# A change to a kernel

A Trainium2 kernel in Tile for eight cores. Each change is traced through the code before it is run; then its result is given, and at the end why.

## The inputs

From the reference program:

~~~python
kernel_name = 'mk_adj_ffn_d1_adj_r2_b4e8ac'
~~~

The reference program's inputs, by name, type and shape, before any split over the cores:

~~~text
x: bfloat16 [128, 64, 128]
adj: bfloat16 [128, 64, 64]
L0_gnn_W_rel: bfloat16 [128, 128]
L0_gnn_b_rel: bfloat16 [128]
L0_gnn_W_root: bfloat16 [128, 128]
L0_gnn_ln_gamma: bfloat16 [128]
L0_gnn_ln_beta: bfloat16 [128]
L0_ffn_Wg: bfloat16 [8, 128]
L0_ffn_bg: bfloat16 [8]
L0_ffn_W1: bfloat16 [8, 512, 128]
L0_ffn_b1: bfloat16 [8, 512]
L0_ffn_W2: bfloat16 [8, 128, 512]
L0_ffn_b2: bfloat16 [8, 128]
~~~

## The kernel

This version passes the check below.

~~~python
from contextlib import ExitStack
from concourse import bass, mybir
from concourse.masks import make_identity
FP32 = mybir.dt.float32
BF16 = mybir.dt.bfloat16
ALU = mybir.AluOpType
ACTF = mybir.ActivationFunctionType
AX = mybir.AxisListType
P = 128
NT = 8
G = 4
TPG = 2
GT = TPG * P
E = 8
HC = 4
EPS = 1e-5
def input_shard_spec():
    ax = ("core_a", "core_b", "hbm")
    return {"x": (ax, None, None), "adj": (ax, None, None)}
def kernel(tc, ins, outs):
    nc = tc.nc
    with ExitStack() as ctx:
        ctx.enter_context(tc.manual_schedule())
        const = ctx.enter_context(tc.sbuf_pool(name="const", bufs=1))
        work = ctx.enter_context(tc.sbuf_pool(name="work", bufs=2))
        small = ctx.enter_context(tc.sbuf_pool(name="small", bufs=2))
        hpool = ctx.enter_context(tc.sbuf_pool(name="hpool", bufs=4))
        ps_up = ctx.enter_context(tc.psum_pool(name="ps_up", bufs=2))
        ps_acc = ctx.enter_context(tc.psum_pool(name="ps_acc", bufs=2))
        ps_m = ctx.enter_context(tc.psum_pool(name="ps_m", bufs=2))
        dram = ctx.enter_context(tc.tile_pool(name="dram", bufs=1, space=bass.MemoryType.DRAM))
        x_sb = const.tile([P, NT, P], BF16, name="x_sb")
        gb = const.tile([P, 2], BF16, name="gb")
        wcat = const.tile([P, 2, P], BF16, name="wcat")
        adj_sb = const.tile([P, NT, P], BF16, name="adj_sb")
        w1n = const.tile([P, E, HC, P], BF16, name="w1n")
        w2n = const.tile([P, E, P, HC], BF16, name="w2n")
        b1r = const.tile([E, P, HC], BF16, name="b1r")
        pad = const.tile([P, 4, P], BF16, name="pad")
        wg_sb = const.tile([E, P + 1], BF16, name="wg_sb")
        eps_t = const.tile([P, 2], FP32, name="eps_t")
        gbf = const.tile([P, 2], FP32, name="gbf")
        wgp = const.tile([P, 2, P], BF16, name="wgp")
        wgd = const.tile([E, P], FP32, name="wgd")
        wgT = const.tile([P, 2, E], BF16, name="wgT")
        ident = const.tile([P, P], BF16, name="ident")
        adjT = const.tile([P, NT, P], BF16, name="adjT")
        b1n = const.tile([P, HC, E], BF16, name="b1n")
        wT = const.tile([P, E, 2, HC, P], BF16, name="wT")
        zt_bufs = [const.tile([P, TPG, P], BF16, name=f"zb{k}") for k in range(2)]
        cc_bufs = [const.tile([P, TPG, P], BF16, name=f"cb{k}") for k in range(2)]
        xv = ins["x"][:, :, :].flatten().rearrange("(t p d) -> p t d", p=P, d=P)
        av = ins["adj"][:, :, :].rearrange("(t b) i j -> b i t j", b=2)
        w1v = ins["L0_ffn_W1"][:, :, :].rearrange("e (p c) d -> p e c d", c=HC)
        w2v = ins["L0_ffn_W2"][:, :, :].rearrange("e d (p c) -> d e p c", c=HC)
        make_identity(nc, ident[:])
        nc.vector.memset(adj_sb[:], 0.0)
        nc.vector.memset(pad[:], 0.0)
        nc.vector.memset(pad[0:1, 0, :], 1.0)
        nc.vector.memset(eps_t[:, 0:1], EPS)
        nc.vector.memset(eps_t[:, 1:2], EPS * EPS)
        nc.vector.memset(wgp[:], 0.0)
        for k in range(2):
            nc.vector.memset(zt_bufs[k][:], 1.0)
            nc.vector.memset(cc_bufs[k][:], 0.0)
        nc.sync.dma_start(out=x_sb[:, 0:2, :], in_=xv[:, 0:2, :])
        nc.scalar.dma_start(out=wcat[:, 0, :], in_=ins["L0_gnn_W_rel"][:, :])
        nc.scalar.dma_start(out=wcat[:, 1, :], in_=ins["L0_gnn_W_root"][:, :])
        nc.scalar.preload_act_table_set("natural_log_exp_and_others")
        nc.gpsimd.dma_start(out=gb[:, 0:1], in_=ins["L0_gnn_ln_gamma"][:].unsqueeze(1))
        nc.gpsimd.dma_start(out=gb[:, 1:2], in_=ins["L0_gnn_ln_beta"][:].unsqueeze(1))
        nc.gpsimd.dma_start(out=b1r[:], in_=ins["L0_ffn_b1"][:, :].rearrange("e (p c) -> e p c", c=HC))
        nc.sync.dma_start(out=adj_sb[0:64, :, 0:64], in_=av[0])
        nc.sync.dma_start(out=adj_sb[64:128, :, 64:128], in_=av[1])
        nc.sync.dma_start(out=w1n[:, 0:2], in_=w1v[:, 0:2])
        nc.sync.dma_start(out=w2n[:, 0:2], in_=w2v[:, 0:2])
        nc.sync.dma_start(out=x_sb[:, 2:4, :], in_=xv[:, 2:4, :])
        nc.gpsimd.dma_start(out=pad[0:1, 1, :], in_=ins["L0_gnn_b_rel"][:].unsqueeze(0))
        nc.gpsimd.dma_start(out=wg_sb[:, 0:P], in_=ins["L0_ffn_Wg"][:, :])
        nc.gpsimd.dma_start(out=wg_sb[:, P:P + 1], in_=ins["L0_ffn_bg"][:].unsqueeze(1))
        nc.sync.dma_start(out=w1n[:, 2:4], in_=w1v[:, 2:4])
        nc.sync.dma_start(out=w2n[:, 2:4], in_=w2v[:, 2:4])
        nc.sync.dma_start(out=w1n[:, 4:8], in_=w1v[:, 4:8])
        nc.sync.dma_start(out=w2n[:, 4:8], in_=w2v[:, 4:8])
        nc.sync.dma_start(out=x_sb[:, 4:NT, :], in_=xv[:, 4:NT, :])
        nc.sync.dma_start(out=pad[0:E, 2, :], in_=ins["L0_ffn_b2"][:, :])
        def prep_gate():
            nc.vector.tensor_scalar(out=wgd[:], in0=wg_sb[:, 0:P], scalar1=wg_sb[:, P - 1:P], scalar2=None,
                                    op0=ALU.subtract)
            nc.vector.tensor_copy(wgd[:, P - 1:P], wg_sb[:, P:P + 1])
            nc.vector.tensor_copy(wgp[0:E, 0, :], wgd[:])
            nc.vector.tensor_tensor(out=wgp[0:E, 1, :], in0=wgd[:], in1=wgp[0:E, 0, :], op=ALU.subtract)
            pwg = ps_acc.tile([P, 2, P], BF16, name="acc")
            nc.tensor.transpose(pwg[:, 0, :], wgp[:, 0, :], ident[:])
            nc.tensor.transpose(pwg[:, 1, :], wgp[:, 1, :], ident[:])
            nc.vector.tensor_copy(wgT[:], pwg[:, :, 0:E])
        def prep_adj(q, eng):
            pa = ps_acc.tile([P, 4, P], BF16, name="acc")
            for k in range(4):
                nc.tensor.transpose(pa[:, k, :], adj_sb[:, 4 * q + k, :], ident[:])
            if eng:
                nc.scalar.copy(adjT[:, 4 * q:4 * q + 4, :], pa[:])
            else:
                nc.vector.tensor_copy(adjT[:, 4 * q:4 * q + 4, :], pa[:])
        def prep_b1():
            pb = ps_acc.tile([P, HC, E], BF16, name="acc")
            for c in range(HC):
                nc.tensor.transpose(pb[:, c, :], b1r[:, :, c], ident[0:E, 0:E])
            nc.vector.tensor_copy(b1n[:], pb[:])
        w1p_t = {}
        pw_t = {}
        def prep_sub(e):
            w1p = work.tile([P, HC, P], BF16, name="w1p", bufs=3)
            w1p_t[e] = w1p
            nc.gpsimd.tensor_tensor(out=w1p[:, :, 0:P - 1], in0=w1n[:, e, :, 0:P - 1],
                                    in1=w1n[:, e, :, P - 1:P].to_broadcast([P, HC, P - 1]), op=ALU.subtract)
            nc.gpsimd.tensor_copy(w1p[:, :, P - 1:P], b1n[:, :, e].unsqueeze(2))
        def prep_w2(e):
            pw_t[e] = ps_up.tile([P, 2, HC, P], BF16, name="pup")
            for c in range(HC):
                nc.tensor.transpose(pw_t[e][:, 1, c, :], w2n[:, e, :, c], ident[:])
        def prep_w1(e, eng):
            for c in range(HC):
                nc.tensor.transpose(pw_t[e][:, 0, c, :], w1p_t[e][:, c, :], ident[:])
            if eng == 0:
                nc.vector.tensor_copy(wT[:, e], pw_t[e][:])
            else:
                nc.scalar.copy(wT[:, e], pw_t[e][:])
        def ln_stats(src, tag):
            st = small.tile([P, TPG, 6], FP32, name="st" + tag)
            mv = small.tile([P, TPG, 2], FP32, name="mv" + tag)
            for t in range(TPG):
                nc.vector.bn_stats(out=st[:, t, :], in_=src[:, t, :])
            for t in range(TPG):
                nc.vector.bn_aggr(out=mv[:, t, :], in_=st[:, t, :])
            return mv
        mine = const.tile([P, NT, P], BF16, name="mine")
        every = [const.tile([P, 8, TPG, P], BF16, name=f"every{g}") for g in range(G)]
        def front(g, res):
            early = nc.vector if g == 0 else nc.gpsimd
            xg = x_sb[:, TPG * g:TPG * (g + 1), :]
            mv = ln_stats(xg, "a")
            yield
            lnv = small.tile([P, 2, TPG], FP32, name="lnv")
            rr = small.tile([P, 2, TPG], FP32, name="rr")
            nc.scalar.activation(lnv[:, 1, :], mv[:, :, 1], ACTF.Ln, bias=eps_t[:, 1:2], scale=1.0 + EPS)
            nc.scalar.activation(rr[:, 1, :], lnv[:, 1, :], ACTF.Exp, scale=-0.5)
            nc.scalar.activation(lnv[:, 0, :], mv[:, :, 1], ACTF.Ln, bias=eps_t[:, 0:1], scale=1.0)
            nc.scalar.activation(rr[:, 0, :], lnv[:, 0, :], ACTF.Exp, scale=-0.5)
            yield
            hn = work.tile([P, TPG, P], BF16, name="hn")
            for t in range(TPG):
                nc.vector.tensor_scalar(out=hn[:, t, :], in0=xg[:, t, :], scalar1=mv[:, t, 0:1],
                                        scalar2=rr[:, 1, t:t + 1], op0=ALU.subtract, op1=ALU.mult)
            yield
            pt = ps_m.tile([P, TPG, P], BF16, name="pm")
            for t in range(TPG):
                nc.tensor.transpose(pt[:, t, :], hn[:, t, :], ident[:])
            yield
            hT = work.tile([P, TPG, P], BF16, name="hT")
            if g == 0:
                nc.vector.tensor_scalar(out=hT[:], in0=pt[:], scalar1=gbf[:, 0:1], scalar2=gbf[:, 1:2], op0=ALU.mult, op1=ALU.add)
            else:
                nc.scalar.activation(hT[:], pt[:], ACTF.Identity, bias=gbf[:, 1:2], scale=gbf[:, 0:1])
            ab = small.tile([P, 3, TPG], FP32, name="ab")
            early.tensor_scalar(out=ab[:, 0, :], in0=rr[:, 0, :], scalar1=1.0, scalar2=1.0, op0=ALU.mult, op1=ALU.add)
            early.tensor_tensor(out=ab[:, 1, :], in0=rr[:, 0, :], in1=mv[:, :, 0], op=ALU.mult)
            early.tensor_scalar(out=ab[:, 2, :], in0=ab[:, 1, :], scalar1=-1.0, scalar2=0.0, op0=ALU.mult, op1=ALU.add)
            s = work.tile([P, TPG, P], FP32, name="s")
            for t in range(TPG):
                early.tensor_scalar(out=s[:, t, :], in0=xg[:, t, :], scalar1=ab[:, 0, t:t + 1],
                                    scalar2=ab[:, 2, t:t + 1], op0=ALU.mult, op1=ALU.add)
            yield
            pu = ps_m.tile([P, TPG, P], FP32, name="pm")
            for t in range(TPG):
                nc.tensor.matmul(pu[:, t, :], lhsT=hT[:, t, :], rhs=wcat[:, 0, :], start=(t == 0), stop=(t == TPG - 1))
            pc = ps_m.tile([P, TPG, P], FP32, name="pm")
            for t in range(TPG):
                nc.tensor.matmul(pc[:, t, :], lhsT=hT[:, t, :], rhs=wcat[:, 1, :], start=(t == 0), stop=False)
            for t in range(TPG):
                nc.tensor.matmul(pc[:, t, :], lhsT=pad[:, 0, :], rhs=pad[:, 1, :], start=False, stop=False)
            yield
            u = work.tile([P, TPG, P], BF16, name="u")
            nc.scalar.copy(u[:], pu[:])
            yield
            for t in range(TPG):
                nc.tensor.matmul(pc[:, t, :], lhsT=adjT[:, TPG * g + t, :], rhs=u[:, t, :], start=False, stop=(t == TPG - 1))
            yield
            y = work.tile([P, TPG, P], FP32, name="y", bufs=4)
            nc.vector.scalar_tensor_tensor(out=y[:], in0=pc[:], scalar=0.0, in1=s[:], op0=ALU.max, op1=ALU.add)
            mv2 = ln_stats(y, "b")
            yield
            ln2 = small.tile([P, TPG], FP32, name="ln2")
            nc.scalar.activation(ln2[:], mv2[:, :, 1], ACTF.Ln, bias=eps_t[:, 0:1], scale=1.0)
            r2 = small.tile([P, TPG], FP32, name="r2")
            nc.scalar.activation(r2[:], ln2[:], ACTF.Exp, scale=-0.5)
            yield
            z = zt_bufs[g % 2]
            for t in range(TPG):
                nc.vector.tensor_scalar(out=z[:, t, 0:P - 1], in0=y[:, t, 0:P - 1], scalar1=mv2[:, t, 0:1],
                                        scalar2=r2[:, t:t + 1], op0=ALU.subtract, op1=ALU.mult)
            yield
            pz = ps_m.tile([P, TPG, P], BF16, name="pm")
            for t in range(TPG):
                nc.tensor.transpose(pz[:, t, :], z[:, t, :], ident[:])
            yield
            zT = work.tile([P, GT], BF16, name="zT")
            nc.scalar.copy(zT[:], pz[:].rearrange("p t q -> p (t q)"))
            res["zT"], res["y"] = zT, y
            yield
            pg = ps_m.tile([P, TPG, E], FP32, name="pm")
            for t in range(TPG):
                for k in range(2):
                    nc.tensor.matmul(pg[:, t, :], lhsT=zT[:, t * P:(t + 1) * P], rhs=wgT[:, k, :],
                                     start=(t == 0 and k == 0), stop=(t == TPG - 1 and k == 1))
            yield
            mx = small.tile([P, TPG, 8], FP32, name="mx")
            for t in range(TPG):
                nc.vector.max(out=mx[:, t, :], in_=pg[:, t, :])
            dd = small.tile([P, TPG, E], FP32, name="dd")
            nc.vector.tensor_tensor(out=dd[:], in0=pg[:], in1=mx[:, :, 0:1].to_broadcast([P, TPG, E]), op=ALU.subtract)
            mk = small.tile([P, TPG, E], FP32, name="mk")
            nc.vector.tensor_tensor(out=mk[:], in0=pg[:], in1=mx[:, :, 1:2].to_broadcast([P, TPG, E]), op=ALU.is_ge)
            yield
            ex = small.tile([P, TPG, E], FP32, name="ex")
            nc.scalar.activation(ex[:], dd[:], ACTF.Exp)
            yield
            em = small.tile([P, TPG, E], FP32, name="em")
            nc.vector.tensor_tensor(out=em[:], in0=ex[:], in1=mk[:], op=ALU.mult)
            sm = small.tile([P, TPG], FP32, name="sm")
            nc.vector.reduce_sum(out=sm[:], in_=em[:], axis=AX.X)
            rs = small.tile([P, TPG], FP32, name="rs")
            nc.vector.reciprocal(rs[:], sm[:])
            c = cc_bufs[g % 2]
            if g == 0:
                c32 = small.tile([P, TPG, E], FP32, name="c32")
                nc.vector.tensor_tensor(out=c32[:], in0=em[:], in1=rs[:].unsqueeze(2).to_broadcast([P, TPG, E]), op=ALU.mult)
                nc.vector.tensor_copy(c[:, :, 0:E], c32[:])
                res["c"] = c32
            else:
                nc.vector.tensor_tensor(out=c[:, :, 0:E], in0=em[:], in1=rs[:].unsqueeze(2).to_broadcast([P, TPG, E]), op=ALU.mult)
            yield
            pct = ps_m.tile([P, TPG, P], BF16, name="pm")
            for t in range(TPG):
                nc.tensor.transpose(pct[:, t, :], c[:, t, :], ident[:])
            yield
            cT = work.tile([P, GT], BF16, name="cT")
            nc.vector.tensor_copy(cT[:], pct[:].rearrange("p t q -> p (t q)"))
            res["cT"] = cT
            yield
            if g > 0:
                cd = dram.tile([E, GT], BF16, name=f"cd{g}")
                nc.sync.dma_start(out=cd[:], in_=cT[0:E, :])
                cbc = work.tile([P, E, GT], BF16, name="cbc")
                nc.sync.dma_start(out=cbc[:], in_=cd[:].partition_broadcast(P))
                res["cbc"] = cbc
                yield
        def scale_z(g, k):
            r = res[g]
            if k == 0:
                r["zc"] = work.tile([P, E, GT], BF16, name="zc")
            nc.vector.tensor_tensor(out=r["zc"][:, 2 * k:2 * k + 2, :], in0=r["zT"][:].unsqueeze(1).to_broadcast([P, 2, GT]),
                                    in1=r["cbc"][:, 2 * k:2 * k + 2, :], op=ALU.mult)
        def evac(on_act, pu):
            h = hpool.tile([P, HC, GT], BF16, name="h")
            if on_act:
                nc.scalar.activation(h[:], pu[:], ACTF.Relu)
            else:
                nc.vector.tensor_scalar(out=h[:], in0=pu[:], scalar1=0.0, scalar2=None, op0=ALU.max)
            return h
        def up(e, rhs, on_act):
            pu = ps_up.tile([P, HC, GT], FP32, name="pup")
            for c in range(HC):
                nc.tensor.matmul(pu[:, c, :], lhsT=wT[:, e, 0, c, :], rhs=rhs, start=True, stop=True)
            return evac(on_act, pu)
        def ffn0(r):
            hs = {}
            accs = work.tile([P, TPG, P], FP32, name="accs", bufs=1)
            def down(e):
                pd = ps_acc.tile([P, TPG, P], FP32, name="acc")
                for c in range(HC):
                    for t in range(TPG):
                        nc.tensor.matmul(pd[:, t, :], lhsT=hs[e][:, c, t * P:(t + 1) * P], rhs=wT[:, e, 1, c, :],
                                         start=(c == 0 and t == 0), stop=(c == HC - 1 and t == TPG - 1))
                prev = r["y"] if e == 0 else accs
                for t in range(TPG):
                    nc.vector.scalar_tensor_tensor(out=accs[:, t, :], in0=pd[:, t, :], scalar=r["c"][:, t, e:e + 1],
                                                   in1=prev[:, t, :], op0=ALU.mult, op1=ALU.add)
            for e in range(E):
                hs[e] = up(e, r["zT"][:], e in (0, 1, 3, 4, 6, 7))
                yield
                if e >= 2:
                    down(e - 2)
                    yield
            down(E - 2)
            yield
            down(E - 1)
            pb = ps_acc.tile([P, TPG, P], FP32, name="acc")
            for t in range(TPG):
                nc.tensor.matmul(pb[:, t, :], lhsT=r["cT"][:, t * P:(t + 1) * P], rhs=pad[:, 2, :], start=(t == 0), stop=(t == TPG - 1))
            nc.vector.tensor_tensor(out=mine[:, 0:TPG, :], in0=pb[:], in1=accs[:], op=ALU.add)
            yield
        def ffn(g, r):
            acc = ps_acc.tile([P, TPG, P], FP32, name="acc")
            zc = r["zc"]
            hs = {}
            def down(e, t):
                for c in range(HC):
                    nc.tensor.matmul(acc[:, t, :], lhsT=hs[e][:, c, t * P:(t + 1) * P], rhs=wT[:, e, 1, c, :],
                                     start=False, stop=(e == E - 1 and c == HC - 1 and t == TPG - 1))
            def fin(t0, t1):
                o = mine[:, TPG * g + t0:TPG * g + t1, :]
                nc.vector.tensor_tensor(out=o, in0=acc[:, t0:t1, :], in1=r["y"][:, t0:t1, :], op=ALU.add)
            for e in range(E):
                hs[e] = up(e, zc[:, e, :], e % 2 == 0)
                if e == 1:
                    for t in range(TPG):
                        nc.tensor.matmul(acc[:, t, :], lhsT=r["cT"][:, t * P:(t + 1) * P], rhs=pad[:, 2, :], start=(t == 0), stop=False)
                yield
                if e >= 2:
                    for t in range(TPG):
                        down(e - 2, t)
                    yield
            for e in (E - 2, E - 1):
                for t in range(TPG):
                    down(e, t)
                yield
            fin(0, TPG)
            yield
        def step(gen, n=1):
            for _ in range(n):
                if next(gen, "end") == "end":
                    return False
            return True
        res = [{} for _ in range(G)]
        f = [front(g, res[g]) for g in range(G)]
        step(f[0], 2)
        step(f[1], 1)
        nc.gpsimd.tensor_copy(gbf[:], gb[:])
        step(f[0], 1)
        step(f[1], 1)
        step(f[0], 1)
        prep_adj(0, 1)
        prep_b1()
        prep_sub(0)
        step(f[0], 1)
        step(f[1], 1)
        prep_w2(0)
        step(f[0], 1)
        step(f[1], 1)
        step(f[0], 1)
        prep_w2(1)
        step(f[1], 1)
        step(f[0], 1)
        prep_sub(1)
        prep_w1(0, 1)
        step(f[0], 1)
        step(f[1], 1)
        step(f[0], 1)
        step(f[1], 1)
        prep_gate()
        prep_w1(1, 1)
        step(f[0], 1)
        step(f[1], 1)
        prep_sub(2)
        prep_sub(3)
        step(f[0], 1)
        step(f[1], 1)
        step(f[0], 1)
        step(f[1], 1)
        step(f[0], 1)
        prep_w2(2)
        prep_w1(2, 0)
        step(f[0], 1)
        step(f[1], 1)
        step(f[0], 1)
        step(f[1], 1)
        prep_adj(1, 1)
        step(f[0], 1)
        step(f[1], 1)
        for e in range(4, E):
            prep_sub(e)
        ov = outs[0][:, :, :].flatten().rearrange("(r t p d) -> p r t d", r=8, t=NT, p=P)
        with tc.collective(replica_groups=[list(range(8))], shared_outs=[ev[:] for ev in every], sems=G) as cc:
            inc = [0] * G
            def send(g):
                inc[g] = cc.remote_dma_broadcast_einops(every[g][:], mine[:, TPG * g:TPG * (g + 1), :],
                                                        remote_sem=cc.sems[g], repeat="R p t d -> S p R t d")
            def store(g):
                cc.wait_inc(cc.sems[g], inc[g], acquire=[every[g][:]])
                for t in range(TPG):
                    eng = nc.scalar if (g == G - 1 and t == 1) else nc.sync
                    eng.dma_start(out=ov[:, :, TPG * g + t, :], in_=every[g][:, :, t, :])
            k = 0
            fg = ffn0(res[0])
            while step(fg):
                step(f[1] if k < 8 else f[2])
                if k == 3:
                    step(f[0], 2)
                if k in (0, 2, 4, 6, 8):
                    e = 3 + k // 2
                    prep_w2(e)
                    prep_w1(e, e % 2)
                k += 1
            step(f[1], 100)
            for g in range(1, G):
                for k in range(4):
                    scale_z(g, k)
                fg = ffn(g, res[g])
                k = 0
                while step(fg):
                    if g < 3:
                        if not step(f[2]):
                            step(f[3])
                    k += 1
                    if k == 2:
                        send(g - 1)
                    if k == 10:
                        store(g - 1)
                if g + 1 < G:
                    step(f[g + 1], 100)
            send(G - 1)
            store(G - 1)
~~~

## The check

Each version is built for the chip and then run in the instruction-level simulator with its race detector on. The run must end, and the outputs must be finite and agree with the reference within bounds. A version can fail by a data race, a semaphore race, a deadlock, NaN or inf, wrong values, a read of memory that it has not written, or a refusal by the build. The simulator fills memory that was never written with NaN and refuses most reads of bytes that still belong to an earlier tile. Tile gives a tile its slot at its first write; tiles of one tag take their slots in the order in which the code first writes them, while other ready work may be reordered; a deadlock over slots is found when the kernel is built.

## Change 1, to the kernel above

~~~diff
--- before.py
+++ after.py
@@ -24,7 +24,7 @@
         const = ctx.enter_context(tc.sbuf_pool(name="const", bufs=1))
         work = ctx.enter_context(tc.sbuf_pool(name="work", bufs=2))
         small = ctx.enter_context(tc.sbuf_pool(name="small", bufs=2))
-        hpool = ctx.enter_context(tc.sbuf_pool(name="hpool", bufs=4))
+        hpool = ctx.enter_context(tc.sbuf_pool(name="hpool", bufs=9))
         ps_up = ctx.enter_context(tc.psum_pool(name="ps_up", bufs=2))
         ps_acc = ctx.enter_context(tc.psum_pool(name="ps_acc", bufs=2))
         ps_m = ctx.enter_context(tc.psum_pool(name="ps_m", bufs=2))
@@ -47,39 +47,40 @@
         adjT = const.tile([P, NT, P], BF16, name="adjT")
         b1n = const.tile([P, HC, E], BF16, name="b1n")
         wT = const.tile([P, E, 2, HC, P], BF16, name="wT")
-        zt_bufs = [const.tile([P, TPG, P], BF16, name=f"zb{k}") for k in range(2)]
-        cc_bufs = [const.tile([P, TPG, P], BF16, name=f"cb{k}") for k in range(2)]
+        zt_bufs = [const.tile([P, 2 + 2 * (k == 2), P], BF16, name=f"zb{k}") for k in range(3)]
+        cc_bufs = [const.tile([P, 2 + 2 * (k == 2), P], BF16, name=f"cb{k}") for k in range(3)]
         xv = ins["x"][:, :, :].flatten().rearrange("(t p d) -> p t d", p=P, d=P)
         av = ins["adj"][:, :, :].rearrange("(t b) i j -> b i t j", b=2)
         w1v = ins["L0_ffn_W1"][:, :, :].rearrange("e (p c) d -> p e c d", c=HC)
         w2v = ins["L0_ffn_W2"][:, :, :].rearrange("e d (p c) -> d e p c", c=HC)
-        make_identity(nc, ident[:])
+        nc.sync.dma_start(out=x_sb[:, 0:2, :], in_=xv[:, 0:2, :])
+        nc.scalar.dma_start(out=x_sb[:, 2:4, :], in_=xv[:, 2:4, :])
+        nc.gpsimd.dma_start(out=wcat[:, 0, :], in_=ins["L0_gnn_W_rel"][:, :])
         nc.vector.memset(adj_sb[:], 0.0)
         nc.vector.memset(pad[:], 0.0)
         nc.vector.memset(pad[0:1, 0, :], 1.0)
         nc.vector.memset(eps_t[:, 0:1], EPS)
         nc.vector.memset(eps_t[:, 1:2], EPS * EPS)
         nc.vector.memset(wgp[:], 0.0)
-        for k in range(2):
+        for k in range(3):
             nc.vector.memset(zt_bufs[k][:], 1.0)
             nc.vector.memset(cc_bufs[k][:], 0.0)
-        nc.sync.dma_start(out=x_sb[:, 0:2, :], in_=xv[:, 0:2, :])
-        nc.scalar.dma_start(out=wcat[:, 0, :], in_=ins["L0_gnn_W_rel"][:, :])
-        nc.scalar.dma_start(out=wcat[:, 1, :], in_=ins["L0_gnn_W_root"][:, :])
+        nc.scalar.dma_start(out=w1n[:, 0:2], in_=w1v[:, 0:2])
         nc.scalar.preload_act_table_set("natural_log_exp_and_others")
+        nc.sync.dma_start(out=adj_sb[0:64, :, 0:64], in_=av[0])
+        nc.sync.dma_start(out=adj_sb[64:128, :, 64:128], in_=av[1])
+        make_identity(nc, ident[:])
         nc.gpsimd.dma_start(out=gb[:, 0:1], in_=ins["L0_gnn_ln_gamma"][:].unsqueeze(1))
         nc.gpsimd.dma_start(out=gb[:, 1:2], in_=ins["L0_gnn_ln_beta"][:].unsqueeze(1))
-        nc.gpsimd.dma_start(out=b1r[:], in_=ins["L0_ffn_b1"][:, :].rearrange("e (p c) -> e p c", c=HC))
-        nc.sync.dma_start(out=adj_sb[0:64, :, 0:64], in_=av[0])
-        nc.sync.dma_start(out=adj_sb[64:128, :, 64:128], in_=av[1])
-        nc.sync.dma_start(out=w1n[:, 0:2], in_=w1v[:, 0:2])
+        nc.gpsimd.dma_start(out=wcat[:, 1, :], in_=ins["L0_gnn_W_root"][:, :])
+        nc.gpsimd.tensor_copy(gbf[:], gb[:])
         nc.sync.dma_start(out=w2n[:, 0:2], in_=w2v[:, 0:2])
-        nc.sync.dma_start(out=x_sb[:, 2:4, :], in_=xv[:, 2:4, :])
-        nc.gpsimd.dma_start(out=pad[0:1, 1, :], in_=ins["L0_gnn_b_rel"][:].unsqueeze(0))
-        nc.gpsimd.dma_start(out=wg_sb[:, 0:P], in_=ins["L0_ffn_Wg"][:, :])
-        nc.gpsimd.dma_start(out=wg_sb[:, P:P + 1], in_=ins["L0_ffn_bg"][:].unsqueeze(1))
+        nc.sync.dma_start(out=b1r[:], in_=ins["L0_ffn_b1"][:, :].rearrange("e (p c) -> e p c", c=HC))
         nc.sync.dma_start(out=w1n[:, 2:4], in_=w1v[:, 2:4])
         nc.sync.dma_start(out=w2n[:, 2:4], in_=w2v[:, 2:4])
+        nc.sync.dma_start(out=pad[0:1, 1, :], in_=ins["L0_gnn_b_rel"][:].unsqueeze(0))
+        nc.sync.dma_start(out=wg_sb[:, 0:P], in_=ins["L0_ffn_Wg"][:, :])
+        nc.sync.dma_start(out=wg_sb[:, P:P + 1], in_=ins["L0_ffn_bg"][:].unsqueeze(1))
         nc.sync.dma_start(out=w1n[:, 4:8], in_=w1v[:, 4:8])
         nc.sync.dma_start(out=w2n[:, 4:8], in_=w2v[:, 4:8])
         nc.sync.dma_start(out=x_sb[:, 4:NT, :], in_=xv[:, 4:NT, :])
@@ -109,12 +110,12 @@
             nc.vector.tensor_copy(b1n[:], pb[:])
         w1p_t = {}
         pw_t = {}
-        def prep_sub(e):
+        def prep_sub(e, eng):
             w1p = work.tile([P, HC, P], BF16, name="w1p", bufs=3)
             w1p_t[e] = w1p
-            nc.gpsimd.tensor_tensor(out=w1p[:, :, 0:P - 1], in0=w1n[:, e, :, 0:P - 1],
+            eng.tensor_tensor(out=w1p[:, :, 0:P - 1], in0=w1n[:, e, :, 0:P - 1],
                                     in1=w1n[:, e, :, P - 1:P].to_broadcast([P, HC, P - 1]), op=ALU.subtract)
-            nc.gpsimd.tensor_copy(w1p[:, :, P - 1:P], b1n[:, :, e].unsqueeze(2))
+            eng.tensor_copy(w1p[:, :, P - 1:P], b1n[:, :, e].unsqueeze(2))
         def prep_w2(e):
             pw_t[e] = ps_up.tile([P, 2, HC, P], BF16, name="pup")
             for c in range(HC):
@@ -126,140 +127,161 @@
                 nc.vector.tensor_copy(wT[:, e], pw_t[e][:])
             else:
                 nc.scalar.copy(wT[:, e], pw_t[e][:])
-        def ln_stats(src, tag):
-            st = small.tile([P, TPG, 6], FP32, name="st" + tag)
-            mv = small.tile([P, TPG, 2], FP32, name="mv" + tag)
-            for t in range(TPG):
+        def ln_stats(src, n, tag):
+            st = small.tile([P, n, 6], FP32, name="st" + tag)
+            mv = small.tile([P, n, 2], FP32, name="mv" + tag)
+            for t in range(n):
                 nc.vector.bn_stats(out=st[:, t, :], in_=src[:, t, :])
-            for t in range(TPG):
+            for t in range(n):
                 nc.vector.bn_aggr(out=mv[:, t, :], in_=st[:, t, :])
             return mv
         mine = const.tile([P, NT, P], BF16, name="mine")
-        every = [const.tile([P, 8, TPG, P], BF16, name=f"every{g}") for g in range(G)]
-        def front(g, res):
-            early = nc.vector if g == 0 else nc.gpsimd
-            xg = x_sb[:, TPG * g:TPG * (g + 1), :]
-            mv = ln_stats(xg, "a")
-            yield
-            lnv = small.tile([P, 2, TPG], FP32, name="lnv")
-            rr = small.tile([P, 2, TPG], FP32, name="rr")
+        every = [const.tile([P, 8, 2 if g < 3 else 1, P], BF16, name=f"every{g}") for g in range(G + 1)]
+        def front(k, t0, n, res):
+            sfx = str(n)
+            early = nc.vector if k == 0 else nc.gpsimd
+            xg = x_sb[:, t0:t0 + n, :]
+            mv = ln_stats(xg, n, "a" + sfx)
+            yield
+            lnv = small.tile([P, 2, n], FP32, name="lnv" + sfx)
+            rr = small.tile([P, 2, n], FP32, name="rr" + sfx)
             nc.scalar.activation(lnv[:, 1, :], mv[:, :, 1], ACTF.Ln, bias=eps_t[:, 1:2], scale=1.0 + EPS)
             nc.scalar.activation(rr[:, 1, :], lnv[:, 1, :], ACTF.Exp, scale=-0.5)
             nc.scalar.activation(lnv[:, 0, :], mv[:, :, 1], ACTF.Ln, bias=eps_t[:, 0:1], scale=1.0)
             nc.scalar.activation(rr[:, 0, :], lnv[:, 0, :], ACTF.Exp, scale=-0.5)
             yield
-            hn = work.tile([P, TPG, P], BF16, name="hn")
-            for t in range(TPG):
-                nc.vector.tensor_scalar(out=hn[:, t, :], in0=xg[:, t, :], scalar1=mv[:, t, 0:1],
-                                        scalar2=rr[:, 1, t:t + 1], op0=ALU.subtract, op1=ALU.mult)
-            yield
-            pt = ps_m.tile([P, TPG, P], BF16, name="pm")
-            for t in range(TPG):
+            hn = work.tile([P, n, P], BF16, name="hn" + sfx)
+            if k == 2:
+                hb = small.tile([P, 2, n], FP32, name="hb" + sfx)
+                nc.gpsimd.tensor_tensor(out=hb[:, 0, :], in0=rr[:, 1, :], in1=mv[:, :, 0], op=ALU.mult)
+                nc.gpsimd.tensor_scalar(out=hb[:, 1, :], in0=hb[:, 0, :], scalar1=-1.0, scalar2=0.0, op0=ALU.mult, op1=ALU.add)
+            for t in range(n):
+                if k == 2:
+                    nc.gpsimd.tensor_scalar(out=hn[:, t, :], in0=xg[:, t, :], scalar1=rr[:, 1, t:t + 1],
+                                            scalar2=hb[:, 1, t:t + 1], op0=ALU.mult, op1=ALU.add)
+                else:
+                    nc.vector.tensor_scalar(out=hn[:, t, :], in0=xg[:, t, :], scalar1=mv[:, t, 0:1],
+                                            scalar2=rr[:, 1, t:t + 1], op0=ALU.subtract, op1=ALU.mult)
+            yield
+            pt = ps_m.tile([P, n, P], BF16, name="pm")
+            for t in range(n):
                 nc.tensor.transpose(pt[:, t, :], hn[:, t, :], ident[:])
             yield
-            hT = work.tile([P, TPG, P], BF16, name="hT")
-            if g == 0:
+            hT = work.tile([P, n, P], BF16, name="hT" + sfx)
+            if k == 0:
                 nc.vector.tensor_scalar(out=hT[:], in0=pt[:], scalar1=gbf[:, 0:1], scalar2=gbf[:, 1:2], op0=ALU.mult, op1=ALU.add)
             else:
                 nc.scalar.activation(hT[:], pt[:], ACTF.Identity, bias=gbf[:, 1:2], scale=gbf[:, 0:1])
-            ab = small.tile([P, 3, TPG], FP32, name="ab")
+            ab = small.tile([P, 3, n], FP32, name="ab" + sfx)
             early.tensor_scalar(out=ab[:, 0, :], in0=rr[:, 0, :], scalar1=1.0, scalar2=1.0, op0=ALU.mult, op1=ALU.add)
             early.tensor_tensor(out=ab[:, 1, :], in0=rr[:, 0, :], in1=mv[:, :, 0], op=ALU.mult)
             early.tensor_scalar(out=ab[:, 2, :], in0=ab[:, 1, :], scalar1=-1.0, scalar2=0.0, op0=ALU.mult, op1=ALU.add)
-            s = work.tile([P, TPG, P], FP32, name="s")
-            for t in range(TPG):
+            s = work.tile([P, n, P], FP32, name="s" + sfx)
+            for t in range(n):
                 early.tensor_scalar(out=s[:, t, :], in0=xg[:, t, :], scalar1=ab[:, 0, t:t + 1],
                                     scalar2=ab[:, 2, t:t + 1], op0=ALU.mult, op1=ALU.add)
             yield
-            pu = ps_m.tile([P, TPG, P], FP32, name="pm")
-            for t in range(TPG):
-                nc.tensor.matmul(pu[:, t, :], lhsT=hT[:, t, :], rhs=wcat[:, 0, :], start=(t == 0), stop=(t == TPG - 1))
-            pc = ps_m.tile([P, TPG, P], FP32, name="pm")
-            for t in range(TPG):
+            pu = ps_m.tile([P, n, P], FP32, name="pm")
+            for t in range(n):
+                nc.tensor.matmul(pu[:, t, :], lhsT=hT[:, t, :], rhs=wcat[:, 0, :], start=(t == 0), stop=(t == n - 1))
+            pc = ps_m.tile([P, n, P], FP32, name="pm")
+            for t in range(n):
                 nc.tensor.matmul(pc[:, t, :], lhsT=hT[:, t, :], rhs=wcat[:, 1, :], start=(t == 0), stop=False)
-            for t in range(TPG):
+            for t in range(n):
                 nc.tensor.matmul(pc[:, t, :], lhsT=pad[:, 0, :], rhs=pad[:, 1, :], start=False, stop=False)
             yield
-            u = work.tile([P, TPG, P], BF16, name="u")
+            u = work.tile([P, n, P], BF16, name="u" + sfx)
             nc.scalar.copy(u[:], pu[:])
             yield
-            for t in range(TPG):
-                nc.tensor.matmul(pc[:, t, :], lhsT=adjT[:, TPG * g + t, :], rhs=u[:, t, :], start=False, stop=(t == TPG - 1))
-            yield
-            y = work.tile([P, TPG, P], FP32, name="y", bufs=4)
+            for t in range(n):
+                nc.tensor.matmul(pc[:, t, :], lhsT=adjT[:, t0 + t, :], rhs=u[:, t, :], start=False, stop=(t == n - 1))
+            yield
+            y = work.tile([P, n, P], FP32, name="y" + sfx, bufs=2)
             nc.vector.scalar_tensor_tensor(out=y[:], in0=pc[:], scalar=0.0, in1=s[:], op0=ALU.max, op1=ALU.add)
-            mv2 = ln_stats(y, "b")
-            yield
-            ln2 = small.tile([P, TPG], FP32, name="ln2")
+            mv2 = ln_stats(y, n, "b" + sfx)
+            yield
+            ln2 = small.tile([P, n], FP32, name="ln2" + sfx)
             nc.scalar.activation(ln2[:], mv2[:, :, 1], ACTF.Ln, bias=eps_t[:, 0:1], scale=1.0)
-            r2 = small.tile([P, TPG], FP32, name="r2")
+            r2 = small.tile([P, n], FP32, name="r2" + sfx)
             nc.scalar.activation(r2[:], ln2[:], ACTF.Exp, scale=-0.5)
             yield
-            z = zt_bufs[g % 2]
-            for t in range(TPG):
-                nc.vector.tensor_scalar(out=z[:, t, 0:P - 1], in0=y[:, t, 0:P - 1], scalar1=mv2[:, t, 0:1],
-                                        scalar2=r2[:, t:t + 1], op0=ALU.subtract, op1=ALU.mult)
-            yield
-            pz = ps_m.tile([P, TPG, P], BF16, name="pm")
-            for t in range(TPG):
+            z = zt_bufs[k]
+            if k == 2:
+                zb = small.tile([P, 2, n], FP32, name="zb" + sfx)
+                nc.gpsimd.tensor_tensor(out=zb[:, 0, :], in0=r2[:], in1=mv2[:, :, 0], op=ALU.mult)
+                nc.gpsimd.tensor_scalar(out=zb[:, 1, :], in0=zb[:, 0, :], scalar1=-1.0, scalar2=0.0, op0=ALU.mult, op1=ALU.add)
+            for t in range(n):
+                if k == 2:
+                    nc.gpsimd.tensor_scalar(out=z[:, t, 0:P - 1], in0=y[:, t, 0:P - 1], scalar1=r2[:, t:t + 1],
+                                            scalar2=zb[:, 1, t:t + 1], op0=ALU.mult, op1=ALU.add)
+                else:
+                    nc.vector.tensor_scalar(out=z[:, t, 0:P - 1], in0=y[:, t, 0:P - 1], scalar1=mv2[:, t, 0:1],
+                                            scalar2=r2[:, t:t + 1], op0=ALU.subtract, op1=ALU.mult)
+            yield
+            pz = ps_m.tile([P, n, P], BF16, name="pm")
+            for t in range(n):
                 nc.tensor.transpose(pz[:, t, :], z[:, t, :], ident[:])
             yield
-            zT = work.tile([P, GT], BF16, name="zT")
+            zT = work.tile([P, n * P], BF16, name="zT" + sfx)
             nc.scalar.copy(zT[:], pz[:].rearrange("p t q -> p (t q)"))
-            res["zT"], res["y"] = zT, y
-            yield
-            pg = ps_m.tile([P, TPG, E], FP32, name="pm")
-            for t in range(TPG):
-                for k in range(2):
-                    nc.tensor.matmul(pg[:, t, :], lhsT=zT[:, t * P:(t + 1) * P], rhs=wgT[:, k, :],
-                                     start=(t == 0 and k == 0), stop=(t == TPG - 1 and k == 1))
-            yield
-            mx = small.tile([P, TPG, 8], FP32, name="mx")
-            for t in range(TPG):
+            for j in range(n // 2):
+                res[j]["zT"] = zT[:, j * GT:(j + 1) * GT]
+                res[j]["y"] = y[:, 2 * j:2 * j + 2, :]
+            yield
+            pg = ps_m.tile([P, n, E], FP32, name="pm")
+            for t in range(n):
+                for j in range(2):
+                    nc.tensor.matmul(pg[:, t, :], lhsT=zT[:, t * P:(t + 1) * P], rhs=wgT[:, j, :],
+                                     start=(t == 0 and j == 0), stop=(t == n - 1 and j == 1))
+            yield
+            mx = small.tile([P, n, 8], FP32, name="mx" + sfx)
+            for t in range(n):
                 nc.vector.max(out=mx[:, t, :], in_=pg[:, t, :])
-            dd = small.tile([P, TPG, E], FP32, name="dd")
-            nc.vector.tensor_tensor(out=dd[:], in0=pg[:], in1=mx[:, :, 0:1].to_broadcast([P, TPG, E]), op=ALU.subtract)
-            mk = small.tile([P, TPG, E], FP32, name="mk")
-            nc.vector.tensor_tensor(out=mk[:], in0=pg[:], in1=mx[:, :, 1:2].to_broadcast([P, TPG, E]), op=ALU.is_ge)
-            yield
-            ex = small.tile([P, TPG, E], FP32, name="ex")
+            dd = small.tile([P, n, E], FP32, name="dd" + sfx)
+            nc.vector.tensor_tensor(out=dd[:], in0=pg[:], in1=mx[:, :, 0:1].to_broadcast([P, n, E]), op=ALU.subtract)
+            mk = small.tile([P, n, E], FP32, name="mk" + sfx)
+            nc.vector.tensor_tensor(out=mk[:], in0=pg[:], in1=mx[:, :, 1:2].to_broadcast([P, n, E]), op=ALU.is_ge)
+            yield
+            ex = small.tile([P, n, E], FP32, name="ex" + sfx)
             nc.scalar.activation(ex[:], dd[:], ACTF.Exp)
             yield
-            em = small.tile([P, TPG, E], FP32, name="em")
+            em = small.tile([P, n, E], FP32, name="em" + sfx)
             nc.vector.tensor_tensor(out=em[:], in0=ex[:], in1=mk[:], op=ALU.mult)
-            sm = small.tile([P, TPG], FP32, name="sm")
+            sm = small.tile([P, n], FP32, name="sm" + sfx)
             nc.vector.reduce_sum(out=sm[:], in_=em[:], axis=AX.X)
-            rs = small.tile([P, TPG], FP32, name="rs")
+            rs = small.tile([P, n], FP32, name="rs" + sfx)
             nc.vector.reciprocal(rs[:], sm[:])
-            c = cc_bufs[g % 2]
-            if g == 0:
-                c32 = small.tile([P, TPG, E], FP32, name="c32")
-                nc.vector.tensor_tensor(out=c32[:], in0=em[:], in1=rs[:].unsqueeze(2).to_broadcast([P, TPG, E]), op=ALU.mult)
+            c = cc_bufs[k]
+            if k == 0:
+                c32 = small.tile([P, n, E], FP32, name="c32" + sfx)
+                nc.vector.tensor_tensor(out=c32[:], in0=em[:], in1=rs[:].unsqueeze(2).to_broadcast([P, n, E]), op=ALU.mult)
                 nc.vector.tensor_copy(c[:, :, 0:E], c32[:])
-                res["c"] = c32
-            else:
-                nc.vector.tensor_tensor(out=c[:, :, 0:E], in0=em[:], in1=rs[:].unsqueeze(2).to_broadcast([P, TPG, E]), op=ALU.mult)
-            yield
-            pct = ps_m.tile([P, TPG, P], BF16, name="pm")
-            for t in range(TPG):
+                res[0]["c"] = c32
+            else:
+                nc.vector.tensor_tensor(out=c[:, :, 0:E], in0=em[:], in1=rs[:].unsqueeze(2).to_broadcast([P, n, E]), op=ALU.mult)
+            yield
+            pct = ps_m.tile([P, n, P], BF16, name="pm")
+            for t in range(n):
                 nc.tensor.transpose(pct[:, t, :], c[:, t, :], ident[:])
             yield
-            cT = work.tile([P, GT], BF16, name="cT")
+            cT = work.tile([P, n * P], BF16, name="cT" + sfx)
             nc.vector.tensor_copy(cT[:], pct[:].rearrange("p t q -> p (t q)"))
-            res["cT"] = cT
-            yield
-            if g > 0:
-                cd = dram.tile([E, GT], BF16, name=f"cd{g}")
-                nc.sync.dma_start(out=cd[:], in_=cT[0:E, :])
-                cbc = work.tile([P, E, GT], BF16, name="cbc")
-                nc.sync.dma_start(out=cbc[:], in_=cd[:].partition_broadcast(P))
-                res["cbc"] = cbc
+            for j in range(n // 2):
+                res[j]["cT"] = cT[:, j * GT:(j + 1) * GT]
+            yield
+            if k > 0:
+                for j in range(n // 2):
+                    cd = dram.tile([E, GT], BF16, name=f"cd{k}{j}")
+                    nc.sync.dma_start(out=cd[:], in_=cT[0:E, j * GT:(j + 1) * GT])
+                    cbc = work.tile([P, E, GT], BF16, name="cbc", bufs=3)
+                    nc.sync.dma_start(out=cbc[:], in_=cd[:].partition_broadcast(P))
+                    res[j]["cbc"] = cbc
                 yield
         def scale_z(g, k):
             r = res[g]
             if k == 0:
                 r["zc"] = work.tile([P, E, GT], BF16, name="zc")
-            nc.vector.tensor_tensor(out=r["zc"][:, 2 * k:2 * k + 2, :], in0=r["zT"][:].unsqueeze(1).to_broadcast([P, 2, GT]),
+            nc.vector.tensor_tensor(out=r["zc"][:, 2 * k:2 * k + 2, :], in0=r["zT"].unsqueeze(1).to_broadcast([P, 2, GT]),
                                     in1=r["cbc"][:, 2 * k:2 * k + 2, :], op=ALU.mult)
         def evac(on_act, pu):
             h = hpool.tile([P, HC, GT], BF16, name="h")
@@ -287,7 +309,7 @@
                     nc.vector.scalar_tensor_tensor(out=accs[:, t, :], in0=pd[:, t, :], scalar=r["c"][:, t, e:e + 1],
                                                    in1=prev[:, t, :], op0=ALU.mult, op1=ALU.add)
             for e in range(E):
-                hs[e] = up(e, r["zT"][:], e in (0, 1, 3, 4, 6, 7))
+                hs[e] = up(e, r["zT"], e != 5)
                 yield
                 if e >= 2:
                     down(e - 2)
@@ -301,123 +323,139 @@
             nc.vector.tensor_tensor(out=mine[:, 0:TPG, :], in0=pb[:], in1=accs[:], op=ALU.add)
             yield
         def ffn(g, r):
-            acc = ps_acc.tile([P, TPG, P], FP32, name="acc")
+            last = g == G - 1
+            if last:
+                accs = [ps_acc.tile([P, 1, P], FP32, name="acc") for _ in range(TPG)]
+                acc = [accs[t][:, 0, :] for t in range(TPG)]
+            else:
+                accs = ps_acc.tile([P, TPG, P], FP32, name="acc")
+                acc = [accs[:, t, :] for t in range(TPG)]
             zc = r["zc"]
             hs = {}
             def down(e, t):
                 for c in range(HC):
-                    nc.tensor.matmul(acc[:, t, :], lhsT=hs[e][:, c, t * P:(t + 1) * P], rhs=wT[:, e, 1, c, :],
-                                     start=False, stop=(e == E - 1 and c == HC - 1 and t == TPG - 1))
-            def fin(t0, t1):
-                o = mine[:, TPG * g + t0:TPG * g + t1, :]
-                nc.vector.tensor_tensor(out=o, in0=acc[:, t0:t1, :], in1=r["y"][:, t0:t1, :], op=ALU.add)
+                    nc.tensor.matmul(acc[t], lhsT=hs[e][:, c, t * P:(t + 1) * P], rhs=wT[:, e, 1, c, :],
+                                     start=False, stop=(e == E - 1 and c == HC - 1 and (last or t == TPG - 1)))
+            def fin():
+                nc.vector.tensor_tensor(out=mine[:, TPG * g:TPG * g + TPG, :], in0=accs[:], in1=r["y"], op=ALU.add)
+            def fin_t(t):
+                nc.vector.tensor_tensor(out=mine[:, TPG * g + t, :], in0=acc[t], in1=r["y"][:, t, :], op=ALU.add)
+            ts = (0,) if last else (0, 1)
             for e in range(E):
-                hs[e] = up(e, zc[:, e, :], e % 2 == 0)
+                hs[e] = up(e, zc[:, e, :], e % 2 == 0 or e == 5)
                 if e == 1:
                     for t in range(TPG):
-                        nc.tensor.matmul(acc[:, t, :], lhsT=r["cT"][:, t * P:(t + 1) * P], rhs=pad[:, 2, :], start=(t == 0), stop=False)
+                        nc.tensor.matmul(acc[t], lhsT=r["cT"][:, t * P:(t + 1) * P], rhs=pad[:, 2, :], start=(t == 0 or last), stop=False)
                 yield
                 if e >= 2:
-                    for t in range(TPG):
+                    for t in ts:
                         down(e - 2, t)
                     yield
             for e in (E - 2, E - 1):
-                for t in range(TPG):
+                for t in ts:
                     down(e, t)
                 yield
-            fin(0, TPG)
-            yield
+            if last:
+                fin_t(0)
+                yield
+                for e in range(E):
+                    down(e, 1)
+                fin_t(1)
+                yield
+            else:
+                fin()
+                yield
         def step(gen, n=1):
             for _ in range(n):
                 if next(gen, "end") == "end":
                     return False
             return True
         res = [{} for _ in range(G)]
-        f = [front(g, res[g]) for g in range(G)]
+        f = [front(0, 0, 2, res[0:1]), front(1, 2, 2, res[1:2]), front(2, 4, 4, res[2:4])]
+        V, PL = nc.vector, nc.gpsimd
+        step(f[0], 2)
+        step(f[1], 2)
+        step(f[0], 2)
+        prep_adj(0, 1)
+        prep_b1()
+        prep_sub(0, PL)
+        step(f[0], 1)
+        step(f[0], 1)
+        prep_w2(0)
+        step(f[1], 2)
+        step(f[0], 2)
+        prep_sub(1, PL)
+        step(f[0], 1)
+        step(f[1], 1)
+        prep_w1(0, 1)
+        step(f[1], 1)
+        prep_w2(1)
+        step(f[0], 1)
+        step(f[1], 2)
+        prep_gate()
+        step(f[0], 1)
+        prep_w1(1, 1)
+        step(f[0], 1)
+        step(f[1], 1)
+        step(f[0], 1)
+        prep_sub(2, V)
+        prep_sub(3, PL)
+        step(f[0], 1)
+        prep_w2(2)
+        step(f[1], 1)
+        prep_w1(2, 0)
         step(f[0], 2)
         step(f[1], 1)
-        nc.gpsimd.tensor_copy(gbf[:], gb[:])
-        step(f[0], 1)
-        step(f[1], 1)
-        step(f[0], 1)
-        prep_adj(0, 1)
-        prep_b1()
-        prep_sub(0)
-        step(f[0], 1)
-        step(f[1], 1)
-        prep_w2(0)
-        step(f[0], 1)
-        step(f[1], 1)
-        step(f[0], 1)
-        prep_w2(1)
-        step(f[1], 1)
-        step(f[0], 1)
-        prep_sub(1)
-        prep_w1(0, 1)
-        step(f[0], 1)
-        step(f[1], 1)
-        step(f[0], 1)
-        step(f[1], 1)
-        prep_gate()
-        prep_w1(1, 1)
-        step(f[0], 1)
-        step(f[1], 1)
-        prep_sub(2)
-        prep_sub(3)
-        step(f[0], 1)
-        step(f[1], 1)
-        step(f[0], 1)
-        step(f[1], 1)
-        step(f[0], 1)
-        prep_w2(2)
-        prep_w1(2, 0)
-        step(f[0], 1)
-        step(f[1], 1)
-        step(f[0], 1)
-        step(f[1], 1)
-        prep_adj(1, 1)
-        step(f[0], 1)
-        step(f[1], 1)
-        for e in range(4, E):
-            prep_sub(e)
+        step(f[0], 1)
         ov = outs[0][:, :, :].flatten().rearrange("(r t p d) -> p r t d", r=8, t=NT, p=P)
-        with tc.collective(replica_groups=[list(range(8))], shared_outs=[ev[:] for ev in every], sems=G) as cc:
-            inc = [0] * G
-            def send(g):
-                inc[g] = cc.remote_dma_broadcast_einops(every[g][:], mine[:, TPG * g:TPG * (g + 1), :],
-                                                        remote_sem=cc.sems[g], repeat="R p t d -> S p R t d")
-            def store(g):
-                cc.wait_inc(cc.sems[g], inc[g], acquire=[every[g][:]])
-                for t in range(TPG):
-                    eng = nc.scalar if (g == G - 1 and t == 1) else nc.sync
-                    eng.dma_start(out=ov[:, :, TPG * g + t, :], in_=every[g][:, :, t, :])
+        with tc.collective(replica_groups=[list(range(8))], shared_outs=[ev[:] for ev in every], sems=G + 1) as cc:
+            chunks = [(0, 2), (2, 2), (4, 2), (6, 1), (7, 1)]
+            inc = {}
+            def send(j):
+                t0, n = chunks[j]
+                inc[j] = cc.remote_dma_broadcast_einops(every[j][:], mine[:, t0:t0 + n, :],
+                                                        remote_sem=cc.sems[j], repeat="R p t d -> S p R t d")
+            def store(j):
+                t0, n = chunks[j]
+                cc.wait_inc(cc.sems[j], inc[j], acquire=[every[j][:]])
+                for t in range(n):
+                    nc.sync.dma_start(out=ov[:, :, t0 + t, :], in_=every[j][:, :, t, :])
             k = 0
             fg = ffn0(res[0])
             while step(fg):
-                step(f[1] if k < 8 else f[2])
+                step(f[1])
+                if k >= 5:
+                    step(f[2])
+                if k == 5:
+                    step(f[0], 2)
                 if k == 3:
-                    step(f[0], 2)
+                    prep_adj(1, 1)
                 if k in (0, 2, 4, 6, 8):
                     e = 3 + k // 2
+                    if e < E - 1:
+                        prep_sub(e + 1, V if e + 1 == 5 else PL)
                     prep_w2(e)
                     prep_w1(e, e % 2)
                 k += 1
             step(f[1], 100)
+            for q in range(2):
+                scale_z(1, q)
             for g in range(1, G):
-                for k in range(4):
-                    scale_z(g, k)
                 fg = ffn(g, res[g])
                 k = 0
                 while step(fg):
-                    if g < 3:
-                        if not step(f[2]):
-                            step(f[3])
-                    k += 1
+                    step(f[2])
+                    if k in (0, 3):
+                        scale_z(g, 2 + k // 3)
+                    if k in (10, 12) and g + 1 < G:
+                        scale_z(g + 1, (k - 10) // 2)
                     if k == 2:
                         send(g - 1)
                     if k == 10:
                         store(g - 1)
-                if g + 1 < G:
-                    step(f[g + 1], 100)
-            send(G - 1)
+                    k += 1
+                    if g == G - 1 and k == 17:
+                        send(G - 1)
+            send(G)
             store(G - 1)
+            store(G)
~~~

### Trace

1. The diff, hunk by hunk.
- `hpool` goes from 4 to 9 buffers.
- `zt_bufs` and `cc_bufs` become three tiles each, the third [P,4,P].
- Input DMAs move between queues, and `gbf` is filled early.
- `prep_sub` takes an engine.
- `front(k, t0, n, res)` replaces `front(g, res)`: tags gain a size suffix, the third front covers four tiles, and its `hn` and `z` run on GpSimd.
- `cbc` gets 3 buffers and `y` gets 2 per size.
- `ffn` at g=3 uses two one-tile accumulators and postpones the t=1 downs.
- `every`, `sems`, `send` and `store` become five chunks. The stepping order and `scale_z` placement change.

2. Setup. Every DMA into `adj_sb` or `pad` is still written after its memset, so those write-after-write pairs are visible to Tile. `gbf` is copied after both `gb` DMAs, on tracked bytes. `ident` is written before the first transpose, in f0's fourth segment. `w1n[:, 0:2]` now comes on the ScalarE queue, before `prep_sub(0)` in the code. `b1r` precedes `prep_b1`. No input lost its writer.

3. PSUM sizes. `pup` is at most 4*256*4 = 4096 bytes, two banks, with two slots: 4 banks. `acc` and `pm` take 2 banks each, for 8 in total. With n=4, `pu` and `pc` are 4*128*4 = 2048 bytes, exactly one bank. They stay legal.

4. Accumulation bits with n=4. `pc` has `start=(t == 0)`, so the first matmul clears the bank's bits. Tiles 1 to 3 then overwrite, and the pad and adjacency matmuls add. The Trainium skill's PSUM page allows `first_mm` only on the first matmul of a bank when columns are disjoint. `pg` has the same form through `j`; the old inner `k` was renamed, so the parameter `k` survives for `cc_bufs[k]`. This closes.

5. Do the two `pm` slots deadlock? Segments of a front: 4 writes `pt`, 5 reads it, 6 writes `pu` and `pc`, 7 reads `pu`, 9 reads `pc`, 12/13 `pz`, 14/15 `pg`, 18/19 `pct`.
- #1 pt0, #2 pu0, #3 pc0 (pt0 was read in segment 5).
- #4 pt1, written in `step(f[1], 2)`, needs pu0 freed by `nc.scalar.copy(u[:], pu[:])`, which comes later in `step(f[0], 2)`. That copy is on ScalarE and needs only pu0's earlier matmuls; nothing ahead of it on ScalarE needs pt1. There is no cycle.
- y0 and hT1 are written before #5 pu1 and #6 pc1, freeing #3 and #4.
- #7 pz0 follows u1, #8 pg0 follows y1. The preamble ends with f0 at 17 and f1 at 11.

6. The `ffn0` loop yields 16 times, k=0..15. #9 pz1 is at k=0 and #10 pg1 at k=2, after #8's reads. At k=5 f0 writes and reads #11 pct0. At k=6 #12 pct1 follows pg1's reads. f2 starts at k=5: #13 pt2 at k=8, read at k=9; #14 pu2 and #15 pc2 at k=10, after cT1 and hT2; y at k=13. f2 ends this loop at segment 11. `prep_adj(1, 1)` at k=3 precedes f2's adjacency matmuls at k=12. The pm order is acyclic.

7. `w1p` (3 slots) and `pup`. `prep_sub(3, PL)` needs slot 0, freed by `prep_w1(0, 1)` earlier. In the loop `prep_sub(4..7)` fall at k=0,2,4,6, needing w1p 1..4, whose transposes are at or before k=2; each is therefore ahead. `prep_w1(5)` at k=4 reads the w1p made at k=2. wT for e=3..7 is ready at k=0,2,4,6,8, ahead of the `up` calls at k=4,6,8,10,12. Each `pup` tile is evacuated before the second next one is written.

8. Is GpSimd given an illegal operand? The k==2 branches read `xg`, `rr`, `mv`, `y`, `r2` and `mv2`, all in SBUF. `pt`, `pc`, `pg` remain on ScalarE or VectorE. `zb[:, 1, ...]` is written by GpSimd from `zb[:, 0, :]` before its use as a scalar, through tracked tiles, so Tile supplies the waits. The formula x*r + (-mean*r) equals the former subtract and multiply.

9. Column 127 of z must be 1.0 and columns 8 upward of c zero: `for k in range(3)` memsets both whole tiles, four-wide for k=2. No read of unwritten bytes.

10. Who sets `res` before use? f1 reaches `zT`, `cT`, `cbc` at k=1, 7, 8 of `ffn0`, before `scale_z(1, q)`. f2 starts g=1 at segment 12, so k=1 sets zT, k=7 cT, k=8 cbc for both halves; `scale_z(2, 0)` is at k=10. `res[0]["c"]` is set in segment 17, before `ffn0`. `y4` and `zT4` are single tiles whose halves stay live. `y2` and `zT2` hold f0 and f1 in two slots.

11. `zc` order. Before `ffn(g)`, parts 0 and 1 cover experts 0..3. Part 2 is at k=0 and part 3 at k=3, while `up(4)` is at k=6 and `up(6)` at k=10. Expressions `2 + k // 3` and `(k - 10) // 2` give 2, 3 and 0, 1. zc(3) is written at g=2, k=10, reusing zc(1), whose readers ended in `ffn(1)`.

12. Last group. Both `accs` tiles are first written at e==1, each with `start=(t == 0 or last)`. Would the second start clear the first's bits? PSUM tiles are padded to a bank, so the two slots are separate banks, and the skill's zero region is one bank. Their slots were freed by `fin()` of groups 1 and 2. All eight h tiles stay live for `down(e, 1)`; nine slots hold them. The eighth h of group 3 takes the slot of group 2's seventh, already consumed. `fin_t(0)` reads one bank while TensorE writes the other.

13. Sends. `ffn(3)` emits `fin_t(0)` at index 16; after `k += 1`, k is 17 and `send(3)` ships mine[:, 6:7]. Index 17 emits `fin_t(1)`, then `send(4)` ships mine[:, 7:8]. Chunk widths (2,2,2,1,1) match `every`. `sems=G + 1` gives each its own semaphore, and `inc[j]` is set before `store(j)`. Can `send(4)` satisfy `store(3)`'s wait? It increments `cc.sems[4]`, so no. Each `every[j]` is written by one broadcast and read after its own wait. The output rows 0..7 are all stored once.

14. SBUF. Const is about 65 KiB, hpool 9*2048 = 18 KiB, cbc 12 KiB, zc 8 KiB, the rest of work below 30 KiB. This is well below 208 KiB.

15. No fault stands. The riskiest new access is the late `down(e, 1)` over all eight h tiles into a second open accumulator; `bufs=9` and the separate banks close it. The residual doubt is two remote broadcasts in flight at the end and the builder's handling of a one-wide chunk, neither visible in the lines. A pass is forecast.

Verdict before the run: it passes the check (chance of passing: 86 in 100).

### Result

The version passed the check.

## Why change 1 passed

A near version read memory that it had not written, or went out of bounds:

~~~text
concourse.bass_interp.WorkerFailure: Worker process crashed during simulation: 1 (exit code 1), 2 (exit code 1), 3 (exit code 1), 4 (exit code 1), 5 (exit code 1), 6 (exit code 1), 7 (exit code 1), 8 (exit code 1)
Worker 1 raised RuntimeError: Attempt to read data for sbuf tensor b1n_135 (id: 22) accessed memory that's uninitialized
(The other workers' errors are in this exception's `raised`, and on stderr.)
~~~

From that version to this one (the hunks that bear on the fault; 3 others are left out):

~~~diff
--- before.py
+++ after.py
@@ -372,8 +378,8 @@
         step(f[0], 2)
         prep_adj(0, 1)
+        prep_b1()
         prep_sub(0, PL)
         step(f[0], 1)
         step(f[0], 1)
-        prep_b1()
         prep_w2(0)
         step(f[1], 2)
~~~

The place where it could most easily have broken is the bias column of the first expert. `prep_sub(0, PL)` runs `eng.tensor_copy(w1p[:, :, P - 1:P], b1n[:, :, e].unsqueeze(2))`, and the only writer of `b1n` is `nc.vector.tensor_copy(b1n[:], pb[:])` in `prep_b1()`. Tile derives dependences from the accesses in the order in which the code makes them, so a read placed above its first write has nothing to wait for. The passing version calls `prep_b1()` just before `prep_sub(0, PL)`, as the kernel before the change did.

The near version called it after `prep_sub(0, PL)` and two further steps of `f[0]`. Its message names that tile: `b1n_135`, "accessed memory that's uninitialized". Of the printed lines that differ, only the moved call touches `b1n`. The rule is in the check's text and the message.

The late-send part also holds. Each tile of the last group has its own accumulator, so `start=(t == 0 or last)` cannot clear the other's bits, given the PSUM page's bank-wide zero region. Nine `h` slots keep all eight tiles for `down(e, 1)`. `send(3)` comes after `fin_t(0)`, with its own semaphore.

On a chip. No chip run of this version is shown, and a pass in the simulator leaves that open.

The trace in hindsight. The forecast was right. Steps 12 and 13 decided it for the split last group, and their counts recompute: the eighth `h` of group 3 reuses group 2's seventh slot, and `send(3)` fires at k = 17. Step 2 stopped at "`b1r` precedes `prep_b1`" and step 7 counted `w1p` slots; neither asked whether `b1n` is written before `prep_sub(0, PL)`, the order that the near version broke.

Step 14 is false in "the rest of work below 30 KiB": `w1p` 3, `hn` 3, `hT` 3, `s` 6, `u` 3, `y` 6, `zT` 3, `cT` 3 and `accs` 1 make 31 KiB. The limit stays far off. The result settles, for the simulator, step 15's doubts about two broadcasts in flight and the one-wide chunk.

To carry over. When a change reorders preparation calls in a Tile kernel, list for each helper the tiles that it reads, here `b1n` in `prep_sub`, and check that the call which first writes each stands above it in the code.
